# A change to a kernel

A Trainium2 kernel in Tile for eight cores. Each change is traced through the code before it is run; then its result is given, and at the end why.

## The reference

~~~python
import numpy as np
import jax
import jax.numpy as jnp
def _softmax(x, axis=-1):
    return jax.nn.softmax(x, axis=axis)
def _gelu(x):
    return jax.nn.gelu(x, approximate=True)
def _silu(x):
    return jax.nn.silu(x)
def _sigmoid(x):
    return jax.nn.sigmoid(x)
def _layernorm(x, axis=-1, eps=1e-05):
    m = jnp.mean(x, axis=axis, keepdims=True)
    v = jnp.var(x, axis=axis, keepdims=True)
    return (x - m) / jnp.sqrt(v + eps)
def _scatter_add(tgt, idx, src, axis=0):
    return tgt.at[idx].add(src)
def _segment_sum(src, seg, n):
    return jax.ops.segment_sum(src, seg, n)
kernel_name = 'mk_macaron_d1_jaxref_r8_2745a8'
def setup_float32(seed: int=0):
    np.random.seed(seed)
    _w = jnp.asarray
    def _L0_attn_setup():
        import jax, jax.numpy as jnp
        import numpy as np
        import math
        HIDDEN = 256
        NUM_HEADS = 16
        HEAD_SIZE = HIDDEN // NUM_HEADS
        BATCH = 2
        SEQ = 256
        key = jax.random.key(0)
        k_x, k_wq, k_bq, k_wo, k_bo = jax.random.split(key, 5)
        scale_in = 1.0 / math.sqrt(HIDDEN)
        return {'x': jax.random.normal(k_x, (BATCH, SEQ, HIDDEN), dtype=jnp.float32), 'Wqkv': jax.random.normal(k_wq, (HIDDEN, 3 * HIDDEN), dtype=jnp.float32) * scale_in, 'bqkv': jax.random.normal(k_bq, (3 * HIDDEN,), dtype=jnp.float32) * 0.01, 'Wo': jax.random.normal(k_wo, (HIDDEN, HIDDEN), dtype=jnp.float32) * scale_in, 'bo': jax.random.normal(k_bo, (HIDDEN,), dtype=jnp.float32) * 0.01}
    _L0_attn_in = _L0_attn_setup()
    def _L0_ffn_setup():
        import jax, jax.numpy as jnp
        import numpy as np
        HIDDEN = 256
        N_EXPERTS = 8
        N_SHARED = 2
        TOP_K = 2
        MOE_FF = 176
        SHARED_FF = N_SHARED * MOE_FF
        SCALE = 2.5
        BATCH, SEQ = (2, 128)
        key = jax.random.key(0)
        ks = jax.random.split(key, 8)
        s = 0.02
        return {'hidden_states': jax.random.normal(ks[0], (BATCH, SEQ, HIDDEN), jnp.float32), 'gate_w': jax.random.normal(ks[1], (N_EXPERTS, HIDDEN), jnp.float32) * s, 'shared_wg': jax.random.normal(ks[2], (SHARED_FF, HIDDEN), jnp.float32) * s, 'shared_wu': jax.random.normal(ks[3], (SHARED_FF, HIDDEN), jnp.float32) * s, 'shared_wd': jax.random.normal(ks[4], (HIDDEN, SHARED_FF), jnp.float32) * s, 'exp_wg': jax.random.normal(ks[5], (N_EXPERTS, MOE_FF, HIDDEN), jnp.float32) * s, 'exp_wu': jax.random.normal(ks[6], (N_EXPERTS, MOE_FF, HIDDEN), jnp.float32) * s, 'exp_wd': jax.random.normal(ks[7], (N_EXPERTS, HIDDEN, MOE_FF), jnp.float32) * s}
    _L0_ffn_in = _L0_ffn_setup()
    _d = {'L0_attn_x': _L0_attn_in['x'], 'L0_attn_Wqkv': _L0_attn_in['Wqkv'], 'L0_attn_bqkv': _L0_attn_in['bqkv'], 'L0_attn_Wo': _L0_attn_in['Wo'], 'L0_attn_bo': _L0_attn_in['bo'], 'L0_ffn_gate_w': _L0_ffn_in['gate_w'], 'L0_ffn_shared_wg': _L0_ffn_in['shared_wg'], 'L0_ffn_shared_wu': _L0_ffn_in['shared_wu'], 'L0_ffn_shared_wd': _L0_ffn_in['shared_wd'], 'L0_ffn_exp_wg': _L0_ffn_in['exp_wg'], 'L0_ffn_exp_wu': _L0_ffn_in['exp_wu'], 'L0_ffn_exp_wd': _L0_ffn_in['exp_wd']}
    _x0 = _d['L0_attn_x']
    _d['L0_attn_x'] = jax.random.normal(jax.random.fold_in(jax.random.key(0), 1), (4, 512, 256), dtype=_x0.dtype)
    del _x0
    return _d
def reference_float32(L0_attn_x, L0_attn_Wqkv, L0_attn_bqkv, L0_attn_Wo, L0_attn_bo, L0_ffn_gate_w, L0_ffn_shared_wg, L0_ffn_shared_wu, L0_ffn_shared_wd, L0_ffn_exp_wg, L0_ffn_exp_wu, L0_ffn_exp_wd):
    def _L0_attn_ref(x, Wqkv, bqkv, Wo, bo):
        import jax, jax.numpy as jnp
        import numpy as np
        import math
        HIDDEN = 256
        NUM_HEADS = 16
        HEAD_SIZE = HIDDEN // NUM_HEADS
        BATCH = 2
        SEQ = 256
        b, s, _ = x.shape
        kqv = x @ Wqkv + bqkv
        kqv = kqv.reshape(b, s, 3, NUM_HEADS, HEAD_SIZE)
        q = kqv[:, :, 0]
        k = kqv[:, :, 1]
        v = kqv[:, :, 2]
        scores = jnp.einsum('bsnh,btnh->bnst', k, q) / math.sqrt(HEAD_SIZE)
        ones = jnp.ones_like(scores)
        scores = jnp.triu(scores) + -10000.0 * jnp.tril(ones, k=-1)
        attn = jax.nn.softmax(scores, axis=2)
        out = jnp.einsum('bnkq,bknh->bqnh', attn, v)
        out = out.reshape(b, s, NUM_HEADS * HEAD_SIZE)
        return out @ Wo + bo
    def _L0_ffn_ref(hidden_states, gate_w, shared_wg, shared_wu, shared_wd, exp_wg, exp_wu, exp_wd):
        import jax, jax.numpy as jnp
        import numpy as np
        HIDDEN = 256
        N_EXPERTS = 8
        N_SHARED = 2
        TOP_K = 2
        MOE_FF = 176
        SHARED_FF = N_SHARED * MOE_FF
        SCALE = 2.5
        BATCH, SEQ = (2, 128)
        B, S, D = hidden_states.shape
        T = B * S
        xf = hidden_states.reshape(T, D)
        scores = jax.nn.sigmoid(xf @ gate_w.T)
        topk_w, topk_idx = jax.lax.top_k(scores, TOP_K)
        topk_w = topk_w / (topk_w.sum(axis=-1, keepdims=True) + 1e-20)
        topk_w = topk_w * SCALE
        shared_out = jax.nn.silu(xf @ shared_wg.T) * (xf @ shared_wu.T) @ shared_wd.T
        h = jax.nn.silu(jnp.einsum('td,efd->etf', xf, exp_wg)) * jnp.einsum('td,efd->etf', xf, exp_wu)
        all_out = jnp.einsum('etf,edf->etd', h, exp_wd)
        picked = all_out[topk_idx, jnp.arange(T)[:, None]]
        routed_out = (topk_w[..., None] * picked).sum(axis=1)
        return (shared_out + routed_out).reshape(B, S, D)
    x = L0_attn_x
    x = x + 0.5 * _L0_ffn_ref(_layernorm(x, axis=-1), L0_ffn_gate_w, L0_ffn_shared_wg, L0_ffn_shared_wu, L0_ffn_shared_wd, L0_ffn_exp_wg, L0_ffn_exp_wu, L0_ffn_exp_wd)
    x = x + _L0_attn_ref(_layernorm(x, axis=-1), L0_attn_Wqkv, L0_attn_bqkv, L0_attn_Wo, L0_attn_bo)
    x = x + 0.5 * _L0_ffn_ref(_layernorm(x, axis=-1), L0_ffn_gate_w, L0_ffn_shared_wg, L0_ffn_shared_wu, L0_ffn_shared_wd, L0_ffn_exp_wg, L0_ffn_exp_wu, L0_ffn_exp_wd)
    return x
_drawn_inputs = setup_float32
def setup_float32(seed=0):
    import zlib
    import numpy as np
    out = dict(_drawn_inputs(seed))
    spreads = {}
    factors = {'L0_attn_bqkv': 4.878,
     'L0_attn_bo': 5.872,
     'L0_ffn_gate_w': 8.569,
     'L0_ffn_shared_wg': 2.893,
     'L0_ffn_shared_wu': 2.862,
     'L0_ffn_shared_wd': 2.857,
     'L0_ffn_exp_wg': 2.721,
     'L0_ffn_exp_wu': 2.692,
     'L0_ffn_exp_wd': 2.679}
    for name, (base, spread) in spreads.items():
        noise = np.random.default_rng([zlib.crc32(name.encode()), seed]).standard_normal(out[name].shape)
        drawn = base * np.exp(spread * noise) if base else spread * noise
        out[name] = jnp.asarray(drawn.astype(out[name].dtype))
    for name, factor in factors.items():
        out[name] = (out[name] * factor).astype(out[name].dtype)
    return out
def setup_inputs():
    return {k: jnp.asarray(v).astype(jnp.bfloat16) for k, v in setup_float32(0).items()}
def reference(**inputs):
    out = reference_float32(**{k: v.astype(jnp.float32) for k, v in inputs.items()})
    return jax.tree.map(lambda v: v.astype(jnp.bfloat16), out)
~~~

## The kernel

This version passes the check below.

~~~python
import contextlib
import numpy as np
import ml_dtypes
import concourse.bass as bass
import concourse.tile as tile
from concourse import mybir
from concourse.kernels.custom_comms.operand import DstId, remote_transfer
from concourse.libnrt import (
    PhysicalAddress,
    get_dma_mask_from_physical,
    logical_to_physical_core_id,
)
from concourse.masks import make_identity
F32 = mybir.dt.float32
BF = mybir.dt.bfloat16
ALU = mybir.AluOpType
ACT = mybir.ActivationFunctionType
AX = mybir.AxisListType
PSUM = bass.MemoryType.PSUM
LNEXP = "natural_log_exp_and_others"
NODE = 128
FF = 1408
FFT = 1760
NCH = 14
def input_shard_spec():
    return {"L0_attn_x": (("core_a", "core_b"), None, None)}
def _target(arm, rank):
    lg = arm.logical - arm.logical % 8 + rank
    ph = logical_to_physical_core_id(lg, arm.node_id_4, trn_type="TRN2")
    src = arm.pa.phys
    return PhysicalAddress.from_phys(ph), get_dma_mask_from_physical(src, ph)
def kernel(tc: tile.TileContext, ins: dict, outs: list) -> None:
    nc = tc.nc
    v, s, g, t, sy = nc.vector, nc.scalar, nc.gpsimd, nc.tensor, nc.sync
    out = outs[0]
    x_in = ins["L0_attn_x"]
    jreg = sy.partition_id() % 2
    u = np.arange(64)
    m = np.zeros((2, 128, 64), np.float32)
    for j in range(2):
        m[j, 0:64] = u[:, None] <= u[None, :]
        m[j, 64:128] = (u[:, None] <= u[None, :]) if j == 1 else (u[:, None] < u[None, :])
    mask_d = nc.inline_tensor(m.astype(ml_dtypes.bfloat16), name="maskc")
    with (
        tc.tile_pool(name="const", bufs=1) as cp,
        tc.tile_pool(name="big", bufs=1) as bp,
        tc.tile_pool(name="work", bufs=3) as wk,
        tc.tile_pool(name="ps", bufs=1, space=PSUM) as ps,
    ):
        def p_tile(dt=F32):
            return ps.tile([128, 512 if dt == F32 else 1024], dt, name="ps", tag="P", bufs=8)
        def run(*gens):
            gens = list(gens)
            while gens:
                gens = [q for q in gens if next(q, gens) is not gens]
        st_ = contextlib.ExitStack()
        E = mybir.EngineType
        st_.enter_context(tc.manual_schedule(engines={E.Activation, E.PE, E.DVE, E.Pool}))
        s.preload_act_table(ACT.Silu)
        idf = cp.tile([128, 128], F32, name="idf")
        make_identity(nc, idf[:])
        idb = cp.tile([128, 128], BF, name="idb")
        v.tensor_copy(out=idb[:], in_=idf[:])
        ones = cp.tile([128, 128], BF, name="ones")
        v.memset(ones[:], 1.0)
        mhalf = cp.tile([128, 1], F32, name="mhalf")
        v.memset(mhalf[:], -0.5)
        tops = []
        for i in range(4):
            top = cp.tile([128, 8], F32, name=f"top{i}")
            v.memset(top[:], -1.0)
            tops.append(top)
        x0 = bp.tile([128, 2, 256], BF, name="x0")
        sy.dma_start(
            out=x0[:],
            in_=x_in[0].rearrange("(k p j) d -> j p k d", k=2, p=128)[bass.ds(jreg, 1)],
        )
        gw = cp.tile([8, 256], BF, name="gw")
        s.dma_start(out=gw[:], in_=ins["L0_ffn_gate_w"][:, :])
        wS, wE = {}, {}
        for nm in ("wg", "wu"):
            wS[nm] = bp.tile([128, 2, 384], BF, name=nm + "S")
            wE[nm] = bp.tile([128, 2, FF], BF, name=nm + "E")
            v.memset(wS[nm][:, :, 352:], 0.0)
        for nm in ("wg", "wu"):
            sy.dma_start_transpose(out=wS[nm][:, :, 0:352], in_=ins["L0_ffn_shared_" + nm][:, :])
        for nm in ("wg", "wu"):
            sy.dma_start_transpose(
                out=wE[nm][:], in_=ins["L0_ffn_exp_" + nm].rearrange("e f d -> (e f) d")
            )
        wdn = bp.tile([128, 8, 2, 176], BF, name="wdn")
        sy.dma_start(out=wdn[:], in_=ins["L0_ffn_exp_wd"].rearrange("e (p r) f -> p e (r f)", r=2))
        sdn = bp.tile([128, 2, 352], BF, name="sdn")
        sy.dma_start(out=sdn[:], in_=ins["L0_ffn_shared_wd"].rearrange("(p r) f -> p r f", r=2))
        wqkv = bp.tile([128, 2, 768], BF, name="wqkv")
        sy.dma_start(out=wqkv[:], in_=ins["L0_attn_Wqkv"].rearrange("(k p) f -> p k f", p=128))
        wo = bp.tile([128, 2, 256], BF, name="wo")
        sy.dma_start(out=wo[:], in_=ins["L0_attn_Wo"].rearrange("(k p) f -> p k f", p=128))
        brow = cp.tile([1, 768], BF, name="brow")
        sy.dma_start(out=brow[:], in_=ins["L0_attn_bqkv"].rearrange("(o f) -> o f", o=1))
        bo = cp.tile([1, 256], BF, name="bo")
        sy.dma_start(out=bo[:], in_=ins["L0_attn_bo"].rearrange("(o f) -> o f", o=1))
        mask = cp.tile([128, 64], BF, name="mask")
        sy.dma_start(out=mask[:], in_=mask_d[bass.ds(jreg, 1)].rearrange("o p f -> (o p) f"))
        wop = bp.tile([128, 4, 256], BF, name="wop")
        g.memset(wop[:].bitcast(F32), 0.0)
        qw = bp.tile([128, 2, 2, 16, 32], BF, name="qw")
        g.memset(qw[:].bitcast(F32), 0.0)
        Vp = bp.tile([128, 4, 16, 32], BF, name="Vp")
        v.memset(Vp[:].bitcast(F32), 0.0)
        bpad = cp.tile([1, 2, 16, 32], BF, name="bpad")
        v.memset(bpad[:].bitcast(F32), 0.0)
        wdT = bp.tile([128, NCH, 256], BF, name="wdT")
        v.memset(wdT[96:128, 2, :].bitcast(F32), 0.0)
        for j in range(4):
            sy.dma_start(
                out=wop[32 * j : 32 * j + 16, :, :],
                in_=ins["L0_attn_Wo"].rearrange("(c j i) d -> j i c d", j=4, i=16)[j],
            )
        gwT = cp.tile([128, 2, 8], F32, name="gwT")
        p = p_tile(BF)
        for k in range(2):
            t.transpose(p[:, k * 8 : k * 8 + 8], gw[:, k * 128 : (k + 1) * 128], idb[0:8, 0:8])
        v.tensor_copy(out=gwT[:], in_=p[:, 0:16].rearrange("p (k e) -> p k e", k=2))
        def norm(x, xn):
            st = wk.tile([128, 6], F32, name="st")
            mv = wk.tile([128, 2], F32, name="mv")
            rs = wk.tile([128, 1], F32, name="rs")
            v.bn_stats(out=st[:], in_=x)
            v.bn_aggr(out=mv[:], in_=st[:])
            v.tensor_scalar(out=rs[:], in0=mv[:, 1:2], scalar1=1e-5, scalar2=None, op0=ALU.add)
            g.tensor_tensor(out=rs[:], in0=rs[:], in1=mhalf[:], op=ALU.pow)
            yield
            v.tensor_scalar(out=xn, in0=x, scalar1=mv[:, 0:1], scalar2=rs[:], op0=ALU.subtract, op1=ALU.mult)
        def ln_logits(x, xT, out):
            xn = wk.tile([128, 256], F32, name="xn")
            yield from norm(x, xn[:])
            p = p_tile()
            for k in range(2):
                t.transpose(p[:, k * 128 : (k + 1) * 128], xn[:, k * 128 : (k + 1) * 128], idf[:])
            yield
            pv = p[:, 0:256].rearrange("p (k f) -> p k f", k=2)
            x32 = wk.tile([128, 2, 128], F32, name="x32")
            v.tensor_copy(out=xT, in_=pv)
            s.copy(out=x32[:], in_=pv)
            yield
            p = p_tile()
            for k in range(2):
                t.matmul(p[:, 0:8], lhsT=x32[:, k, :], rhs=gwT[:, k, :], start=(k == 0), stop=(k == 1))
            sl = wk.tile([128, 8], F32, name="sl")
            s.activation(out=sl[:], in_=p[:, 0:8], func=ACT.Silu)
            out.extend((p[:, 0:8], sl))
        def each(n, shape, dt, nm):
            return [wk.tile(shape, dt, name=f"{nm}{i}") for i in range(n)]
        def route(lg):
            n = len(lg)
            r = range(n)
            sc, m8, rest = (each(n, [128, 8], F32, nm) for nm in ("sc", "m8", "rest"))
            den, w, w16 = each(n, [128, 1], F32, "den"), each(n, [128, 8], F32, "w"), each(n, [128, 8, 16], BF, "w16")
            tp = [tops.pop() for _ in r]
            for i in r:
                v.tensor_scalar(out=sc[i][:], in0=lg[i][0], scalar1=1e-30, scalar2=None, op0=ALU.add)
            for i in r:
                v.reciprocal(out=sc[i][:], in_=sc[i][:])
            for i in r:
                v.tensor_tensor(out=sc[i][:], in0=sc[i][:], in1=lg[i][1][:], op=ALU.mult)
            for i in r:
                v.max(out=m8[i][:], in_=sc[i][:])
            for i in r:
                v.tensor_copy(out=tp[i][:, 0:2], in_=m8[i][:, 0:2])
                v.tensor_scalar(
                    out=den[i][:], in0=m8[i][:, 0:1], scalar1=m8[i][:, 1:2], scalar2=1e-20, op0=ALU.add, op1=ALU.add
                )
            for i in r:
                v.match_replace(out=rest[i][:], in_to_replace=tp[i][:], in_values=sc[i][:], imm_value=0.0)
                v.reciprocal(out=den[i][:], in_=den[i][:])
            for i in r:
                v.tensor_tensor(out=w[i][:], in0=sc[i][:], in1=rest[i][:], op=ALU.subtract)
            for i in r:
                v.tensor_scalar(
                    out=w16[i][:],
                    in0=w[i][:].unsqueeze(2).broadcast_to((128, 8, 16)),
                    scalar1=den[i][:],
                    scalar2=1.25,
                    op0=ALU.mult,
                    op1=ALU.mult,
                )
            return w16
        def spread(w16, wb):
            p = p_tile(BF)
            n = len(w16)
            for i in range(n):
                t.transpose(p[:, i * 128 : (i + 1) * 128], w16[i][:].rearrange("p e i -> p (e i)"), idb[:])
            v.tensor_copy(out=wb, in_=p[:, 0 : n * 128])
        def prep_d():
            wdr = bp.tile([128, 2, FF], BF, name="wdr")
            for r in range(2):
                v.tensor_copy(out=wdr[:, r, :].rearrange("p (e f) -> p e f", e=8), in_=wdn[:, :, r, :])
            yield
            for c0 in (3, 7, 11, 0):
                cs = range(c0, {0: 3, 3: 7, 7: 11, 11: 14}[c0])
                p = p_tile(BF)
                for c in cs:
                    for r in range(2):
                        o = ((c - c0) * 2 + r) * 128
                        if c < 3:
                            n = min(128, 352 - c * 128)
                            src = sdn[:, r, c * 128 : c * 128 + n]
                        else:
                            n = 128
                            src = wdr[:, r, c - 3 : FF : 11]
                        t.transpose(p[0:n, o : o + 128], src, idb[:])
                for c in ([0, 1], [2]) if c0 == 0 else (list(cs),):
                    n = 96 if c == [2] else 128
                    src = p[0:n, (c[0] - c0) * 256 : (c[-1] + 1 - c0) * 256].rearrange(
                        "p (c r d) -> p c r d", r=2, d=128
                    )
                    dst = wdT[0:n, c[0] : c[-1] + 1, :].rearrange("p c (d r) -> p c r d", r=2)
                    if c0 == 0:
                        v.tensor_scalar(out=dst, in0=src, scalar1=0.5, scalar2=None, op0=ALU.mult)
                    else:
                        s.copy(out=dst, in_=src)
                yield
        ORDER = (*range(3, NCH), 0, 1, 2)
        def w_chunk(nm, c, k):
            if c < 3:
                return wS[nm][:, k, c * 128 : (c + 1) * 128]
            return wE[nm][:, k, c - 3 : FF : 11]
        def mm_chunks(wn, cs, xT, n):
            P = p_tile()
            for i, c in enumerate(cs):
                for k in range(2):
                    t.matmul(
                        P[:, i * n : (i + 1) * n], lhsT=w_chunk(wn, c, k), rhs=xT[:, k, :], start=(k == 0), stop=(k == 1)
                    )
            return P
        def weigh(sg, cs, wb, n, eng=v):
            i0 = sum(c < 3 for c in cs)
            if i0 < len(cs):
                eng.tensor_tensor(
                    out=sg[:, i0 : len(cs), :],
                    in0=sg[:, i0 : len(cs), :],
                    in1=wb.unsqueeze(1).broadcast_to((128, len(cs) - i0, n)),
                    op=ALU.mult,
                )
        def down(hc, x, xo):
            po = p_tile()
            for i, c in enumerate(ORDER):
                t.matmul(po[:, 0:256], lhsT=hc(c), rhs=wdT[:, c, :], start=(i == 0), stop=(i == NCH - 1))
            yield
            v.tensor_tensor(out=xo, in0=po[:, 0:256], in1=x, op=ALU.add)
        def ffn(xT, wb, hs):
            for ti in range(4):
                cs = range(4 * ti, min(4 * ti + 4, NCH))
                n = len(cs)
                P = mm_chunks("wg", cs, xT, 128)
                sg = wk.tile([128, 4, 128], BF, name="sg")
                s.activation(out=sg[:, 0:n, :].rearrange("p i f -> p (i f)"), in_=P[:, 0 : n * 128], func=ACT.Silu)
                P = mm_chunks("wu", cs, xT, 128)
                weigh(sg, cs, wb, 128)
                h = wk.tile([128, 4, 128], BF, name=f"h{ti}", bufs=2)
                v.tensor_tensor(
                    out=h[:, 0:n, :].rearrange("p i f -> p (i f)"),
                    in0=P[:, 0 : n * 128],
                    in1=sg[:, 0:n, :].rearrange("p i f -> p (i f)"),
                    op=ALU.mult,
                )
                hs.append(h)
                yield
        bcol = cp.tile([128, 8], F32, name="bcol")
        bob = cp.tile([128, 256], F32, name="bob")
        bvc = cp.tile([128, 2], BF, name="bvc")
        def prep_q():
            for qk in range(2):
                g.tensor_copy(
                    out=qw[:, :, qk, :, 0:16],
                    in_=wqkv[:, :, qk * 256 : (qk + 1) * 256].rearrange("p k (h n) -> p k h n", h=16),
                )
            g.tensor_copy(
                out=bpad[:, :, :, 0:16], in_=brow[:, 0:512].rearrange("o (q h n) -> o q h n", q=2, h=16)
            )
        def prep_b():
            pb = p_tile()
            bpv = bpad[:].rearrange("o q h n -> o (q h n)")
            for c in range(8):
                t.matmul(
                    pb[:, c : c + 1], lhsT=bpv[:, c * 128 : (c + 1) * 128], rhs=ones[0:1, 0:1], start=True, stop=True
                )
            for c in range(2):
                t.matmul(
                    pb[:, 8 + c : 9 + c],
                    lhsT=brow[:, 512 + c * 128 : 512 + (c + 1) * 128],
                    rhs=ones[0:1, 0:1],
                    start=True,
                    stop=True,
                )
            s.copy(out=bcol[:], in_=pb[:, 0:8])
            s.copy(out=bvc[:], in_=pb[:, 8:10])
        def prep_o():
            pb3 = p_tile()
            for c in range(2):
                t.matmul(
                    pb3[:, 0:256],
                    lhsT=bvc[:, c : c + 1].broadcast_to((128, 128)),
                    rhs=wo[:, c, :],
                    start=(c == 0),
                    stop=False,
                )
            t.matmul(pb3[:, 0:256], lhsT=ones[0:1, :], rhs=bo[:], start=False, stop=True)
            s.copy(out=bob[:], in_=pb3[:, 0:256])
        x1 = [bp.tile([128, 256], F32, name=f"x1{b}") for b in range(2)]
        x2 = [bp.tile([128, 256], F32, name=f"x2{b}") for b in range(2)]
        xT2 = [bp.tile([128, 2, 128], BF, name=f"xTb{b}") for b in range(2)]
        xTp = [bp.tile([128, 2, 128], BF, name=f"xTp{b}") for b in range(2)]
        def norm2(b):
            xn = wk.tile([128, 256], BF, name="xnb")
            yield from norm(x1[b][:], xn[:])
            yield
            p = p_tile(BF)
            for k in range(2):
                t.transpose(p[:, k * 128 : (k + 1) * 128], xn[:, k * 128 : (k + 1) * 128], idb[:])
            v.tensor_copy(out=xT2[b][:], in_=p[:, 0:256].rearrange("p (k f) -> p k f", k=2))
        def send2(b, cc):
            for arm in tc.SwitchCoreId([mybir.EngineType.Pool], n=4 * NODE):
                pa, mk = _target(arm, (arm.logical % 8) ^ 1)
                assert mk == 0xFFFF, mk
                cc.remote_dma(
                    xTp[b][:], xT2[b][:], remote_sem=cc.sems[b], pid=pa.pnc, routing_id=pa.rid, dma_engine_mask=mk
                )
            cc.wait_inc(cc.sems[b], 16, acquire=[xTp[b][:]])
        qT = [bp.tile([128, 4, 128], BF, name=f"qT{b}") for b in range(2)]
        kT = [bp.tile([128, 4, 2, 2, 64], BF, name=f"kT{b}") for b in range(2)]
        oT = [bp.tile([128, 4, 128], BF, name=f"oT{b}") for b in range(2)]
        def proj(b, peer):
            qwv = qw[:].rearrange("p k q h n -> p k q (h n)")
            src = (xTp if peer else xT2)[b]
            for qk in (1,) if peer else (0, 1):
                P = p_tile()
                for c in range(4):
                    for k in range(2):
                        t.matmul(
                            P[:, c * 128 : (c + 1) * 128],
                            lhsT=qwv[:, k, qk, c * 128 : (c + 1) * 128],
                            rhs=src[:, k, :],
                            start=(k == 0),
                            stop=(k == 1),
                        )
                pin = P[:].rearrange("p (c f) -> p c f", c=4)
                bias = bcol[:, 4 * qk : 4 * qk + 4].unsqueeze(2).broadcast_to((128, 4, 128))
                if qk:
                    v.tensor_tensor(
                        out=kT[b][:, :, :, peer, :],
                        in0=pin.rearrange("p c (k f) -> p c k f", k=2),
                        in1=bias.rearrange("p c (k f) -> p c k f", k=2),
                        op=ALU.add,
                    )
                else:
                    v.tensor_tensor(out=qT[b][:], in0=pin, in1=bias, op=ALU.add)
                yield
            P = p_tile()
            o = 64 * peer
            for kb in range(2):
                for k in range(2):
                    t.matmul(
                        P[o : o + 64, kb * 256 : (kb + 1) * 256],
                        lhsT=src[:, k, kb * 64 : (kb + 1) * 64],
                        rhs=wqkv[:, k, 512:768],
                        start=(k == 0),
                        stop=(k == 1),
                    )
            s.copy(
                out=Vp[o : o + 64, 2 * b : 2 * b + 2, :, 0:16],
                in_=P[o : o + 64, :].rearrange("p (k h n) -> p k h n", k=2, h=16),
            )
        mk4 = mask[:].unsqueeze(1).broadcast_to((128, 4, 64))
        mk2 = mask[:].unsqueeze(1).broadcast_to((128, 2, 64))
        def smm(dst, b, c, j, kb):
            sl = slice(32 * j, 32 * j + 32)
            q0 = 64 if kb == 2 * b + 1 else 0
            t.matmul(
                dst,
                lhsT=kT[kb // 2][sl, c, kb % 2].rearrange("p o f -> p (o f)"),
                rhs=qT[b][sl, c, q0:128],
                start=True,
                stop=True,
            )
        def exp_tiles(Ps, nz, w, masked, mk, nm):
            pts = []
            for j in range(4):
                pt = wk.tile([128, 512], BF, name=f"{nm}{j}", bufs=2)
                if nz > 1:
                    s.activation(
                        out=pt[:].rearrange("p (z f) -> p z f", z=nz)[:, :, 0:w],
                        in_=Ps[j][:].rearrange("p (z f) -> p z f", z=nz)[:, :, 0:w],
                        func=ACT.Exp,
                        scale=0.25,
                    )
                else:
                    s.activation(out=pt[:, 0:w], in_=Ps[j][:, 0:w], func=ACT.Exp, scale=0.25)
                dg = pt[:, masked:512].rearrange("p (z f) -> p z f", f=128)[:, :, 0:64]
                v.tensor_tensor(out=dg, in0=dg, in1=mk, op=ALU.mult)
                pts.append(pt)
            return pts
        def att0(c2):
            Ps = [p_tile() for _ in range(4)]
            for z in range(2):
                for kb in range(2):
                    for j in range(4):
                        o = z * 256 + kb * 128
                        smm(Ps[j][:, o : o + 128 - 64 * kb], 0, 2 * c2 + z, j, kb)
            return exp_tiles(Ps, 2, 192, 0, mk4, "pa")
        def pv0(c, pts):
            z = (c % 2) * 256
            pv(0, c, lambda j, kb: pts[j][:, z + kb * 128 : z + kb * 128 + 128 - 64 * kb])
        def att1(c):
            Ps = [p_tile() for _ in range(4)]
            for kb in range(4):
                for j in range(4):
                    smm(Ps[j][:, kb * 128 : kb * 128 + (64 if kb == 3 else 128)], 1, c, j, kb)
            return exp_tiles(Ps, 1, 448, 256, mk2, "pb")
        def pv1(c, pts):
            pv(1, c, lambda j, kb: pts[j][:, kb * 128 : kb * 128 + (64 if kb == 3 else 128)])
        def pv(b, c, p_of):
            os_ = p_tile()
            nk = 2 * b + 2
            for sm in range(2):
                for kb in range(nk):
                    q0 = 64 if kb == nk - 1 else 0
                    for j in range(4):
                        t.matmul(
                            os_[32 * j : 32 * j + 32, sm * 128 + q0 : (sm + 1) * 128],
                            lhsT=ones[:, 0:32] if sm else Vp[:, kb, 4 * c + j, :],
                            rhs=p_of(j, kb),
                            start=(kb == 0),
                            stop=(kb == nk - 1),
                            skip_group_check=True,
                        )
            rec = wk.tile([128, 128], F32, name="rec")
            v.reciprocal(out=rec[:], in_=os_[:, 128:256])
            v.tensor_tensor(out=oT[b][:, c, :], in0=os_[:, 0:128], in1=rec[:], op=ALU.mult)
        def out_proj(b):
            pw = p_tile()
            for c in range(4):
                t.matmul(pw[:, 0:256], lhsT=oT[b][:, c, :], rhs=wop[:, c, :], start=(c == 0), stop=(c == 3))
            v.tensor_tensor(out=x2[b][:], in0=pw[:, 0:256], in1=x1[b][:], op=ALU.add)
        every = [bp.tile([128, 8, 256], BF, name=f"every{b}") for b in range(2)]
        def gather(b, cc):
            ev = every[b]
            for arm in tc.SwitchCoreId([mybir.EngineType.Pool], n=4 * NODE):
                pa, mk = _target(arm, 0)
                r = arm.logical % 8
                if r:
                    cc.remote_dma(
                        ev[:, r, :],
                        ev[:, 0, :],
                        remote_sem=cc.sems[b],
                        pid=pa.pnc,
                        routing_id=pa.rid,
                        dma_engine_mask=mk,
                    )
                else:
                    cc.wait_entry_barrier(synchronizes=[ev[:, 1:, :]])
                    tot = 0
                    for q in range(1, 8):
                        ph = logical_to_physical_core_id(arm.logical + q, arm.node_id_4, trn_type="TRN2")
                        tot += bin(get_dma_mask_from_physical(ph, arm.pa.phys)).count("1")
                    cc.wait_inc(cc.sems[b], tot, acquire=[ev[:, 1:, :]])
            with tc.If(sy.partition_id() == 0):
                ov = out.rearrange("b (k p j) d -> k p b (j d)", k=2, p=128)[b]
                ei = ev[:].rearrange("p (b j) d -> p b (j d)", j=2)
                for i in range(2):
                    sy.dma_start(out=ov[:, 2 * i : 2 * i + 2, :], in_=ei[:, 2 * i : 2 * i + 2, :])
        st2 = contextlib.ExitStack()
        xT1 = bp.tile([128, 2, 256], BF, name="xT1")
        wb1 = bp.tile([128, 256], BF, name="wb1")
        sg1 = bp.tile([128, NCH, 256], BF, name="sg1")
        hs1 = bp.tile([128, NCH, 256], BF, name="hs1")
        lg1 = [[], []]
        run(*(ln_logits(x0[:, b, :], xT1[:, :, b * 128 : (b + 1) * 128], lg1[b]) for b in range(2)))
        def pair(i):
            return range(2 * i, 2 * i + 2)
        def two(a, i):
            return a[:, 2 * i : 2 * i + 2, :]
        def gate1(i):
            P = mm_chunks("wg", pair(i), xT1, 256)
            s.activation(out=two(sg1, i).rearrange("p i f -> p (i f)"), in_=P[:], func=ACT.Silu)
        def up1(i):
            P = mm_chunks("wu", pair(i), xT1, 256)
            v.tensor_tensor(
                out=two(hs1, i).rearrange("p i f -> p (i f)"),
                in0=P[:],
                in1=two(sg1, i).rearrange("p i f -> p (i f)"),
                op=ALU.mult,
            )
        gate1(0)
        w16 = route(lg1)
        up1(0)
        for i in range(1, 6):
            gate1(i)
        spread(w16, wb1[:])
        gate1(6)
        for i in range(1, 7):
            weigh(two(sg1, i), pair(i), wb1[:], 256, v if i < 4 else g)
        pd = prep_d()
        for i in range(1, 7):
            up1(i)
            if i == 3:
                next(pd)
        prep_q()
        run(pd)
        s.preload_act_table(ACT.Exp)
        cc = st2.enter_context(
            tc.collective(replica_groups=[list(range(8))], shared_outs=[xTp[0][:], xTp[1][:]], sems=3)
        )
        passed = cc.remote_sem_update_broadcast(cc.sems[2]).ins
        n2 = [norm2(b) for b in range(2)]
        dn = [down(lambda c, o=o: hs1[:, c, o : o + 128], x0[:, b, :], x1[b][:]) for b, o in ((0, 0), (1, 128))]
        next(dn[0])
        run(dn[0])
        next(n2[0])
        prep_b()
        next(dn[1])
        next(n2[0])
        run(dn[1])
        run(n2[0])
        send2(0, cc)
        next(n2[1])
        pj = proj(0, 0)
        next(pj)
        next(n2[1])
        next(pj)
        run(n2[1])
        send2(1, cc)
        cc.wait_inc(cc.sems[2], passed.remote_sem_inc(), acquire=[xTp[1][:]])
        st2.close()
        run(pj)
        run(proj(0, 1))
        p0 = att0(0)
        run(proj(1, 0))
        p1 = att0(1)
        run(proj(1, 1))
        pv0(0, p0)
        q0 = att1(0)
        prep_o()
        for b in range(2):
            g.tensor_tensor(out=x1[b][:], in0=x1[b][:], in1=bob[:], op=ALU.add)
        pv0(1, p0)
        pv0(2, p1)
        q1 = att1(1)
        pv0(3, p1)
        pv1(0, q0)
        q2 = att1(2)
        out_proj(0)
        xT3 = [bp.tile([128, 2, 128], BF, name=f"xT3{b}") for b in range(2)]
        wb3 = [bp.tile([128, 128], BF, name=f"wb3{b}") for b in range(2)]
        lg3 = [[], []]
        l3 = [ln_logits(x2[b][:], xT3[b][:], lg3[b]) for b in range(2)]
        q3 = att1(3)
        s.preload_act_table(ACT.Silu)
        next(l3[0])
        pv1(1, q1)
        next(l3[0])
        pv1(2, q2)
        next(l3[0])
        pv1(3, q3)
        run(l3[0])
        hs = [[], []]
        f = [ffn(xT3[b], wb3[b][:], hs[b]) for b in range(2)]
        w16 = route(lg3[:1])
        out_proj(1)
        next(l3[1])
        spread(w16, wb3[0][:])
        next(f[0])
        next(l3[1])
        next(f[0])
        next(l3[1])
        next(f[0])
        run(l3[1])
        w16 = route(lg3[1:])
        run(f[0])
        dn = [
            down(lambda c, b=b: hs[b][c // 4][:, c % 4, :], x2[b][:], every[b][:, 0, :]) for b in range(2)
        ]
        spread(w16, wb3[1][:])
        next(dn[0])
        run(dn[0])
        cc = st2.enter_context(
            tc.collective(replica_groups=[list(range(8))], shared_outs=[e[:, 1:, :] for e in every], sems=2)
        )
        gather(0, cc)
        run(f[1])
        run(dn[1])
        st_.close()
        gather(1, cc)
        st2.close()
~~~

## The check

Each version is built for the chip and then run in the instruction-level simulator with its race detector on. The run must end, and the outputs must be finite and agree with the reference within bounds. A version can fail by a data race, a semaphore race, a deadlock, NaN or inf, wrong values, a read of memory that it has not written, or a refusal by the build. The simulator fills memory that was never written with NaN and refuses most reads of bytes that still belong to an earlier tile. Tile gives a tile its slot at its first write; tiles of one tag take their slots in the order in which the code first writes them, while other ready work may be reordered; a deadlock over slots is found when the kernel is built.

## Change 1, to the kernel above

~~~diff
--- before.py
+++ after.py
@@ -41,6 +41,13 @@
         m[j, 0:64] = u[:, None] <= u[None, :]
         m[j, 64:128] = (u[:, None] <= u[None, :]) if j == 1 else (u[:, None] < u[None, :])
     mask_d = nc.inline_tensor(m.astype(ml_dtypes.bfloat16), name="maskc")
+    f = np.zeros((2, 128, 2, 2, 128), np.float32)
+    for j in range(2):
+        for kb in range(2):
+            f[j, 64 * kb : 64 * kb + 64, 0, kb] = m[j].T
+        f[j, 64:128, 0, 0] = 1.0
+    f[:, :, 1] = -40000.0 * (1.0 - f[:, :, 0])
+    full_d = nc.inline_tensor(f, name="maskq")
     with (
         tc.tile_pool(name="const", bufs=1) as cp,
         tc.tile_pool(name="big", bufs=1) as bp,
@@ -66,7 +73,7 @@
         mhalf = cp.tile([128, 1], F32, name="mhalf")
         v.memset(mhalf[:], -0.5)
         tops = []
-        for i in range(4):
+        for i in range(6):
             top = cp.tile([128, 8], F32, name=f"top{i}")
             v.memset(top[:], -1.0)
             tops.append(top)
@@ -435,9 +442,58 @@
                             stop=(kb == nk - 1),
                             skip_group_check=True,
                         )
-            rec = wk.tile([128, 128], F32, name="rec")
-            v.reciprocal(out=rec[:], in_=os_[:, 128:256])
-            v.tensor_tensor(out=oT[b][:, c, :], in0=os_[:, 0:128], in1=rec[:], op=ALU.mult)
+            rec = recs[:, b, c, :]
+            v.reciprocal(out=rec, in_=os_[:, 128:256])
+            v.tensor_tensor(out=oT[b][:, c, :], in0=os_[:, 0:128], in1=rec, op=ALU.mult)
+        def in_range(b):
+            cl = wk.tile([128, 512], F32, name="cl", bufs=1)
+            r = recs[:, b].rearrange("p c f -> p (c f)")
+            g.tensor_scalar(out=cl[:], in0=r, scalar1=1e-30, scalar2=1e30, op0=ALU.max, op1=ALU.min)
+            g.tensor_tensor(out=cl[:], in0=cl[:], in1=r, op=ALU.subtract)
+            g.tensor_scalar(out=cl[:], in0=cl[:], scalar1=1e38, scalar2=None, op0=ALU.mult)
+            g.tensor_tensor(out=oks[:, b, :], in0=cl[:], in1=cl[:], op=ALU.mult)
+        def count():
+            p = p_tile()
+            for b in range(2):
+                t.matmul(p[0:1, :], lhsT=ones[:, 0:1], rhs=oks[:, b, :], start=(b == 0), stop=(b == 1))
+            s.activation(out=okc[:], in_=p[0:1, :], func=ACT.Copy, accum_out=bad[:, 0:1])
+        def attend_max(b, fm):
+            nk = 2 * b + 2
+            w = nk * 128
+            for c in range(4):
+                pts = []
+                for j in range(4):
+                    sl = slice(32 * j, 32 * j + 32)
+                    P = p_tile()
+                    for kb in range(nk):
+                        t.matmul(
+                            P[:, kb * 128 : (kb + 1) * 128],
+                            lhsT=qT[b][sl, c, :],
+                            rhs=kT[kb // 2][sl, c, kb % 2].rearrange("p o f -> p (o f)"),
+                            start=True,
+                            stop=True,
+                        )
+                    sc = wk.tile([128, 512], F32, name="scm", bufs=2)
+                    s.copy(out=sc[:, 0:w], in_=P[:, 0:w])
+                    dg = sc[:, w - 256 : w]
+                    v.tensor_tensor(out=dg, in0=dg, in1=fm[:, 0, :], op=ALU.mult)
+                    v.tensor_tensor(out=dg, in0=dg, in1=fm[:, 1, :], op=ALU.add)
+                    mx = wk.tile([128, 1], F32, name="mx", bufs=2)
+                    v.reduce_max(out=mx[:], in_=sc[:, 0:w], axis=AX.X)
+                    v.tensor_scalar(out=mx[:], in0=mx[:], scalar1=-0.25, scalar2=None, op0=ALU.mult)
+                    pm = wk.tile([128, 512], BF, name="pm", bufs=2)
+                    s.activation(out=pm[:, 0:w], in_=sc[:, 0:w], func=ACT.Exp, scale=0.25, bias=mx[:])
+                    T = p_tile(BF)
+                    for kb in range(nk):
+                        t.transpose(T[:, kb * 128 : (kb + 1) * 128], pm[:, kb * 128 : (kb + 1) * 128], idb[:])
+                    pt = wk.tile([128, 512], BF, name=f"pt{j}", bufs=2)
+                    v.tensor_copy(out=pt[:, 0:w], in_=T[:, 0:w])
+                    pts.append(pt)
+                pv(b, c, lambda j, kb: pts[j][:, kb * 128 + (64 if kb == nk - 1 else 0) : (kb + 1) * 128])
+        recs = bp.tile([128, 2, 4, 128], F32, name="recs")
+        oks = bp.tile([128, 2, 512], BF, name="oks")
+        okc = cp.tile([1, 512], F32, name="okc")
+        bad = cp.tile([1, 1], F32, name="bad")
         def out_proj(b):
             pw = p_tile()
             for c in range(4):
@@ -560,6 +616,7 @@
         next(l3[0])
         pv1(1, q1)
         next(l3[0])
+        in_range(0)
         pv1(2, q2)
         next(l3[0])
         pv1(3, q3)
@@ -569,6 +626,7 @@
         w16 = route(lg3[:1])
         out_proj(1)
         next(l3[1])
+        in_range(1)
         spread(w16, wb3[0][:])
         next(f[0])
         next(l3[1])
@@ -577,19 +635,36 @@
         next(f[0])
         run(l3[1])
         w16 = route(lg3[1:])
+        count()
         run(f[0])
-        dn = [
-            down(lambda c, b=b: hs[b][c // 4][:, c % 4, :], x2[b][:], every[b][:, 0, :]) for b in range(2)
-        ]
+        def down3(b):
+            return down(lambda c: hs[b][c // 4][:, c % 4, :], x2[b][:], every[b][:, 0, :])
         spread(w16, wb3[1][:])
-        next(dn[0])
-        run(dn[0])
+        run(down3(0))
         cc = st2.enter_context(
             tc.collective(replica_groups=[list(range(8))], shared_outs=[e[:, 1:, :] for e in every], sems=2)
         )
+        nbad = nc.values_load(
+            bad[0:1, 0:1].bitcast(mybir.dt.int32), skip_runtime_bounds_check_because="only compared with 0"
+        )
+        with tc.If(nbad != 0, preferred_fallthrough_block=False):
+            fm = bp.tile([128, 2, 256], F32, name="fm")
+            sy.dma_start(out=fm[:], in_=full_d[bass.ds(jreg, 1)].rearrange("o p z k f -> (o p) z (k f)"))
+            s.preload_act_table(ACT.Exp)
+            for b in range(2):
+                attend_max(b, fm)
+                out_proj(b)
+            s.preload_act_table(ACT.Silu)
+            for b in range(2):
+                lg = []
+                run(ln_logits(x2[b][:], xT3[b][:], lg))
+                spread(route([lg]), wb3[b][:])
+            hs[0].clear()
+            run(ffn(xT3[0], wb3[0][:], hs[0]))
+            run(down3(0))
         gather(0, cc)
         run(f[1])
-        run(dn[1])
+        run(down3(1))
         st_.close()
         gather(1, cc)
         st2.close()
~~~

### Trace

1. The diff, hunk by hunk.
 - A numpy array `f` of shape (2,128,2,2,128) becomes the DRAM constant `maskq`.
 - `tops` grows from 4 tiles to 6.
 - `pv` writes its reciprocal into `recs[:, b, c, :]` instead of a `rec` tile.
 - New helpers: `in_range` (Pool; `cl`, `oks`), `count` (a PSUM tile, `okc`, `bad`), `attend_max` (tags P, `scm`, `mx`, `pm`, `pt0`..`pt3`). New tiles: `recs`, `oks`, `okc`, `bad`.
 - Calls `in_range(0)`, `in_range(1)` and `count()` are placed in the attention tail and the second FFN.
 - `dn` becomes `down3(b)`. After the second collective opens come `values_load` and a `tc.If` that recomputes attention, routing, the FFN and `every[0][:, 0, :]`.

2. Constant shapes. `m[j].T` is (64,128), and `f[j, 64*kb:64*kb+64, 0, kb]` is (64,128). `f[:, :, 1]` is (2,128,2,128), as is its source. Later `f = [ffn(...)...]` rebinds the name, but `inline_tensor` has already consumed the array. This closes.

3. `tops`. `route` pops one per token tile: `route(lg1)` takes 2, `lg3[:1]` takes 1, `lg3[1:]` takes 1, and the If's loop takes 2. That is 6 of 6. Each was memset to -1.0 before any use, so columns 2..7 are written.

4. Are all bytes of `recs` written before `in_range` reads them? `pv0(3, p1)` precedes `in_range(0)`, and c=0,1,2 come earlier still. For b=1, `pv1(0..3)` all precede `in_range(1)`, which follows `out_proj(1)`. Each call writes `recs[:, b, c, :]`, 128 columns on 128 partitions. The reciprocal reads `os_[:, 128:256]`, which the sm=1 pass fills: kb=0 writes the full 128 columns with q0=0. No unwritten byte remains. Tile tracks the Vector-to-Pool dependency.

5. Legality of `in_range`. All operands are in SBUF (`recs`, `cl`, `oks`), so the rule that GpSimd cannot touch PSUM is kept. `cl` has bufs=1. The second call's first write waits for the first call's readers, which sit earlier on the same Pool queue, so no cycle forms.
 The product written to bf16 `oks` is elementwise, not an accumulation.

6. `count`. The lhsT is `ones[:, 0:1]` (K=128, M=1) and the rhs is 512 bf16 columns, so the fp32 output is exactly 2 KiB, one bank. The two b steps use start on the first and stop on the second. Scalar then reads `p[0:1, :]` with Copy, writing `okc` and `bad`. The Trainium skill says cheap functions such as copy appear in every activation table set, so the active Silu set serves. Its accumulator output adds the fp32 results along the free dimension, giving `bad` its only value before the load.

7. Which value appears in `bad`? For these inputs the row sums are positive and moderate, so r lies within [1e-30, 1e30]. Clamping returns r itself, r - r = 0, 0 * 1e38 = 0, 0 * 0 = +0. The sum of 512 zeros is +0.0, with int32 bits 0. The branch is skipped on the check's data. If it were taken by an inf or NaN, the bits would be nonzero, which is the intended direction.

8. Can the load read `bad` too early? `nc.values_load` reads a tile that Scalar writes. That is a traced access inside Tile, which supplies the waits. The keyword arguments of `values_load` and `preferred_fallthrough_block` are not shown elsewhere, so nothing is concluded from them.

9. Does any tile remain open across the If? `f[1]` has not had its first `next`. `f[0]`, `l3[0]` and `l3[1]` are exhausted. `run(down3(0))` has finished with its PSUM tile. `spread(w16, wb3[1][:])` has also finished. So no P slot is held by a half-run generator.
 Slots for `h0` (bufs=2): `f[0]` takes the first, the If's `ffn` the second, `f[1]` the first again after `down3(0)` has read it. The If's own `down3(0)` reads the second inside the If. No deadlock over slots.

10. P slots inside `attend_max`. Each j takes P and T, each evacuated at once by `s.copy` and `v.tensor_copy`. Then `pv` takes one. At most a few of 8 are live. `pt0`..`pt3` have two slots each and are read by the `pv` of the same c. For c=2, `pt0` waits for `pv` of c=0, which is earlier in code. This closes.

11. Operands in the branch must be legal for the build even if skipped. The scores matmul has lhsT `qT[b][sl, c, :]`, 32 partitions by 128, and rhs [32,128], both starting at 32*j. It writes P columns kb*128, last end 512. `sc` is read over `0:w`, w=256 or 512, all written. The transposes go bf16 to bf16 `T`, with even unit-stride runs. The activation's `bias=mx[:]` is [128,1]. `fm` is [128,2,256] and the DMA view (o p) z (k f) with o=1 has the same shape. `jreg` is a Sync register expression and the DMA is on `sy`.

12. Semantics of the branch. Key blocks b*2 and b*2+1 are the last 256 score columns, matching `sc[:, w-256:w]`. Queries 64..127 see block 0 fully (`f[j, 64:128, 0, 0] = 1.0`), and queries 0..63 have zeros for kb=1. After the transpose, rows are keys, and the lambda's +64 for the last block matches `q0 = 64` in `pv`. `x1` already contains `bob`, so `out_proj` rewrites `x2` correctly.

13. Activation tables. The branch loads Exp, then Silu before `ln_logits`. The skipped path already has Silu. Both paths reach `f[1]` with Silu active.

14. `every[0][:, 0, :]` is written before the If and possibly within it, both before `gather(0)` sends it. The collective's `shared_outs` are `e[:, 1:, :]`, so the local slice is not open to remote writes. The number of increments on `cc.sems[b]` is untouched, because the If issues no remote transfer.

15. Does `down3` bind correctly? It takes b as a parameter, and `hs[0].clear()` precedes the refill by `ffn`. On the skipped path the device code of `gather(0)` sends the earlier result. `run(down3(1))` uses `hs[1]`, filled by `run(f[1])`.

16. SBUF growth is `recs` 4 KiB, `oks` 2, `okc` 2, `fm` 2, `cl` 2, `scm` 4, `pm` 2 and `pt` 8, about 26 KiB. The former tiles total roughly 130 KiB (`big` about 88, `const` about 7, `work` about 35). About 156 KiB stays far under the roughly 208 KiB the Trainium skill gives as usable.

17. Weighing. No fault follows from the printed lines. The riskiest new access is the register load of `bad` together with an If over all engines in a manual schedule and an open collective. `s.activation(... accum_out=bad[:, 0:1])` writes it before, and the existing `tc.If` in `gather(0)` shows only a Sync-only body there, so some build risk remains. The forecast is a pass, with a refusal by the build as the likeliest alternative.

Verdict before the run: it passes the check (chance of passing: 75 in 100).

### Result

The version passed the check.

## Why change 1 passed

A near version produced NaN or inf:

~~~text
concourse.bass_interp.WorkerFailure: Worker process crashed during simulation: 1 (exit code 1), 2 (exit code 1), 4 (exit code 1), 5 (exit code 1), 6 (exit code 1), 7 (exit code 1), 8 (exit code 1)
Worker 1 raised bass_rust.NonfiniteError: cl_1974 has 65536 nonfinite elements, 100%
(The other workers' errors are in this exception's `raised`, and on stderr.)
~~~

From that version to this one:

~~~diff
--- before.py
+++ after.py
@@ -449,5 +449,5 @@
             cl = wk.tile([128, 512], F32, name="cl", bufs=1)
             r = recs[:, b].rearrange("p c f -> p (c f)")
-            g.tensor_scalar(out=cl[:], in0=r, scalar1=1e20, scalar2=1e30, op0=ALU.max, op1=ALU.min)
+            g.tensor_scalar(out=cl[:], in0=r, scalar1=1e-30, scalar2=1e30, op0=ALU.max, op1=ALU.min)
             g.tensor_tensor(out=cl[:], in0=cl[:], in1=r, op=ALU.subtract)
             g.tensor_scalar(out=cl[:], in0=cl[:], scalar1=1e38, scalar2=None, op0=ALU.mult)
~~~

The place most easily broken is the guard that decides whether the new `tc.If` body runs. `in_range` must give exact zero for ordinary reciprocals. The line that keeps it right is `scalar1=1e-30, scalar2=1e30`: a reciprocal of a moderate positive row sum lies between the bounds, so max and min return it unchanged. The subtraction then gives 0, `scalar1=1e38` leaves 0, the square is 0, `count` sums zeros into `bad`, and `nbad != 0` is false.

The near version differs only in that lower bound, `1e20`. There max lifts every moderate r to 1e20, the difference stays about 1e20, and times 1e38 is about 1e58. That is beyond fp32, whose largest value is about 3.4e38, so `cl` becomes inf. The message fits: `cl_1974` has 65536 nonfinite elements, and 128 × 512 = 65536, the whole tile. It names the tile and not the instruction. The passing version subtracts the same `recs` without a nonfinite `cl`, so r is finite; the clamp and the difference are then finite too, which leaves the multiply.

The deciding rule is arithmetic in the code, confirmed by the message. The second access at risk, `bad` read by `values_load`, has its writer earlier in `count`, through `accum_out=bad[:, 0:1]`. The result of a taken branch is not run.

On a chip. No chip run of this version is shown, and a pass in the simulator leaves that open.

The trace in hindsight. Step 7 decided it: r inside the bounds, difference 0, branch skipped. Recounted: `tops` 2 + 1 + 1 + 2 = 6; the `count` output 512 × 4 = 2048 bytes; the growth 4 + 2 + 2 + 2 + 2 + 4 + 2 + 8 = 26 KiB. Step 7's "positive and moderate" was an estimate from the inputs; the near run, with all of `cl` overflowing, agrees with r below 1e20. Step 8 rested on left-out builder code, and step 17 kept that doubt. The pass settles that the build accepts the load and the If. Steps 11 to 13 on the branch's values remain not run.

To carry over. When a change adds a guard that clamps, subtracts and scales by a huge factor, run one typical value through it: the clamp must return that value unchanged, or the scaled difference is no longer zero and can overflow fp32 before the branch is reached.
